# Causal mask folded into the stacked score operands, scores issued one step earlier, and weight and bias splitting moved from VectorE to ScalarE and GpSimd

A Trainium2 kernel in raw Bass, reviewed for correctness before it was run.

## The reference

~~~python
import numpy as np
import jax
import jax.numpy as jnp
def _softmax(x, axis=-1):
    return jax.nn.softmax(x, axis=axis)
def _gelu(x):
    return jax.nn.gelu(x, approximate=True)
def _silu(x):
    return jax.nn.silu(x)
def _sigmoid(x):
    return jax.nn.sigmoid(x)
def _layernorm(x, axis=-1, eps=1e-05):
    m = jnp.mean(x, axis=axis, keepdims=True)
    v = jnp.var(x, axis=axis, keepdims=True)
    return (x - m) / jnp.sqrt(v + eps)
def _scatter_add(tgt, idx, src, axis=0):
    return tgt.at[idx].add(src)
def _segment_sum(src, seg, n):
    return jax.ops.segment_sum(src, seg, n)
kernel_name = 'mk_flamingo_gated_d1_seqx_r4_f8da83'
def setup_inputs(seed: int=0):
    np.random.seed(seed)
    _w = jnp.asarray
    def _rec_inputs():
        import jax
        import jax.numpy as jnp
        _rk = jax.random.key(seed)
        x = 7.22e-05 + 1 * jax.random.normal(jax.random.fold_in(_rk, 1), (64, 128, 256), jnp.float32)
        _lenS = 128 - jax.random.randint(jax.random.fold_in(_rk, 7), (64,), 0, max(1, 128 // 4) + 1, jnp.int32)
        _lenS2 = 128 - jax.random.randint(jax.random.fold_in(_rk, 8), (64,), 0, max(1, 128 // 4) + 1, jnp.int32)
        _ctx_1024P = jax.random.normal(jax.random.fold_in(_rk, 11), (64, 16, 256), jnp.float32)
        _ctx_1024c = jax.random.dirichlet(jax.random.fold_in(_rk, 511), 0.3 * jnp.ones((16,), jnp.float32), (64, 128))
        _ctx_1024t = jnp.einsum('bsk,bkd->bsd', _ctx_1024c, _ctx_1024P)
        _ctx_1024t = _ctx_1024t * jax.lax.rsqrt(jnp.mean(jnp.square(_ctx_1024t)) + 1e-12) * 0.953939
        ctx_1024 = 4.13588e-05 + 0.999923 * (_ctx_1024t + 0.3 * jax.random.normal(jax.random.fold_in(_rk, 611), (64, 128, 256), jnp.float32))
        _g = jax.random.normal(jax.random.fold_in(_rk, 9001), (2, 1), jnp.float32)
        _g = jnp.sign(_g) * jnp.maximum(jnp.abs(_g), 1.0) + (_g == 0) * 1.0
        g_xattn = _g[0]
        g_ffn = _g[1]
        return (x, ctx_1024, g_xattn, g_ffn)
    x, ctx_1024, g_xattn, g_ffn = _rec_inputs()
    def _L0_xattn_setup():
        import jax, jax.numpy as jnp
        import numpy as np
        NUM_HEADS = 16
        key = jax.random.key(seed)
        kq, kk, kv = jax.random.split(key, 3)
        B, S, E = (4, 512, 256)
        Q = jax.random.normal(kq, (B, S, E), dtype=jnp.float32)
        K = jax.random.normal(kk, (B, S, E), dtype=jnp.float32)
        V = jax.random.normal(kv, (B, S, E), dtype=jnp.float32)
        return {'Q': Q, 'K': K, 'V': V}
    _L0_xattn_all = _L0_xattn_setup()
    _L0_xattn_in = {k: v for k, v in _L0_xattn_all.items() if k in ()}
    del _L0_xattn_all
    def _L0_ffn_setup():
        import jax, jax.numpy as jnp
        import numpy as np
        N_BLOCKS = 16
        BLOCK = 64
        TOP_K = N_BLOCKS // 4
        key = jax.random.key(seed)
        ks = jax.random.split(key, 7)
        D, H = (256, 1024)
        s = lambda k, shape, scale: jax.random.normal(k, shape, dtype=jnp.float32) * scale
        return {'x': s(ks[0], (4, 1024, D), 1.0), 'w_router': s(ks[1], (D, N_BLOCKS), 0.03), 'b_router': s(ks[2], (N_BLOCKS,), 0.01), 'w1': s(ks[3], (H, D), 0.03), 'b1': s(ks[4], (H,), 0.01), 'w2': s(ks[5], (D, H), 0.03), 'b2': s(ks[6], (D,), 0.01)}
    _L0_ffn_all = _L0_ffn_setup()
    _L0_ffn_in = {k: v for k, v in _L0_ffn_all.items() if k in ('w_router', 'b_router', 'w1', 'b1', 'w2', 'b2')}
    del _L0_ffn_all
    return {'x': x, 'ctx_1024': ctx_1024, 'g_xattn': g_xattn, 'g_ffn': g_ffn, 'L0_ffn_w_router': _L0_ffn_in['w_router'], 'L0_ffn_b_router': _L0_ffn_in['b_router'], 'L0_ffn_w1': _L0_ffn_in['w1'], 'L0_ffn_b1': _L0_ffn_in['b1'], 'L0_ffn_w2': _L0_ffn_in['w2'], 'L0_ffn_b2': _L0_ffn_in['b2']}
def reference(x, ctx_1024, g_xattn, g_ffn, L0_ffn_w_router, L0_ffn_b_router, L0_ffn_w1, L0_ffn_b1, L0_ffn_w2, L0_ffn_b2):
    import jax
    import jax.numpy as jnp
    def _L0_xattn_ref(Q, K, V):
        import jax, jax.numpy as jnp
        import numpy as np
        NUM_HEADS = 16
        B, S, E = Q.shape
        H = NUM_HEADS
        d_k = E // H
        q = Q.reshape(B, S, H, d_k).transpose(0, 2, 1, 3)
        k = K.reshape(B, S, H, d_k).transpose(0, 2, 1, 3)
        v = V.reshape(B, S, H, d_k).transpose(0, 2, 1, 3)
        scale = 1.0 / np.sqrt(d_k).astype(np.float32)
        scores = jnp.einsum('bhqd,bhkd->bhqk', q, k) * scale
        causal_mask = jnp.tril(jnp.ones((S, S), dtype=bool))
        scores = jnp.where(causal_mask, scores, jnp.finfo(scores.dtype).min)
        attn = jax.nn.softmax(scores, axis=-1)
        out = jnp.einsum('bhqk,bhkd->bhqd', attn, v)
        return out.transpose(0, 2, 1, 3).reshape(B, S, E)
    def _L0_ffn_ref(x, w_router, b_router, w1, b1, w2, b2):
        import jax, jax.numpy as jnp
        import numpy as np
        N_BLOCKS = 16
        BLOCK = 64
        TOP_K = N_BLOCKS // 4
        orig_shape = x.shape
        D = orig_shape[-1]
        xf = x.reshape(-1, D)
        prob = jax.nn.softmax(xf @ w_router + b_router, axis=-1)
        _, idx = jax.lax.top_k(prob, TOP_K)
        mask = (idx[:, :, None] == jnp.arange(N_BLOCKS)[None, None, :]).any(axis=1)
        mask = mask.astype(x.dtype)
        w1b = w1.reshape(N_BLOCKS, BLOCK, D)
        b1b = b1.reshape(N_BLOCKS, BLOCK)
        w2b = jnp.transpose(w2.reshape(D, N_BLOCKS, BLOCK), (1, 2, 0))
        h = jax.nn.relu(jnp.einsum('nd,ebd->neb', xf, w1b) + b1b[None])
        y = jnp.einsum('neb,ebd,ne->nd', h, w2b, mask)
        y = y + b2[None, :]
        return y.reshape(orig_shape)
    x = x + jnp.tanh(g_xattn[0]) * _L0_xattn_ref(_layernorm(x, axis=-1), ctx_1024, ctx_1024)
    x = x + jnp.tanh(g_ffn[0]) * _L0_ffn_ref(_layernorm(x, axis=-1), L0_ffn_w_router, L0_ffn_b_router, L0_ffn_w1, L0_ffn_b1, L0_ffn_w2, L0_ffn_b2)
    return x
_drawn_inputs = setup_inputs
def setup_inputs(seed=0):
    import zlib
    import numpy as np
    out = dict(_drawn_inputs(seed))
    spreads = {}
    factors = {'L0_ffn_b_router': 3.368, 'L0_ffn_b1': 22.703, 'L0_ffn_b2': 7.084}
    for name, (base, spread) in spreads.items():
        noise = np.random.default_rng([zlib.crc32(name.encode()), seed]).standard_normal(out[name].shape)
        drawn = base * np.exp(spread * noise) if base else spread * noise
        out[name] = jnp.asarray(drawn.astype(out[name].dtype))
    for name, factor in factors.items():
        out[name] = (out[name] * factor).astype(out[name].dtype)
    return out
~~~

## The kernel before

This version passed the check below.

Parts that the change does not touch are left out, as marked.

~~~python
from contextlib import ExitStack
import numpy as np
import concourse.bass as bass
from concourse import mybir
ALU = mybir.AluOpType
ACT = mybir.ActivationFunctionType
F32 = mybir.dt.float32
F32R = mybir.dt.float32r
BF16 = mybir.dt.bfloat16
AX_X = mybir.AxisListType.X
P = 128
HEADS = 16
SLOTS = 6
PARTS = 3
BANKS, BANK = 8, 512
GROUP = 4
PAIR = 2
PAD = 32
BLOCKS, TOP_K = 16, 4
LN_EPS = 1e-5
NEG = -(2.0 ** 126)
EXP_LOW = -87.33
TAKEN = -1.0e30
FILLER = 1.0e30
Q_SLOTS = {"high": slice(0, 3), "mid": slice(3, 6, 2), "low": slice(4, 5)}
K_SLOTS = {"high": slice(2, 5), "mid": slice(1, 6, 4), "low": slice(0, 1)}
LOAD_AHEAD = 5
FFN_LAG = 6
class Queue:
# ... lines 30 to 42 left out
    def wait(self, maker, *product):
        if self.engine is not None:
            self.wait_semaphore(maker.semaphore_of(), maker.number[product])
    def wait_semaphore(self, semaphore, value):
        if self.engine is not None and self.waited.get(semaphore.name, 0) < value:
            self.engine.wait_ge(semaphore, value)
            self.waited[semaphore.name] = value
    def settle(self):
        if self.count:
            self.wait_semaphore(self.done, self.count)
    def semaphore_of(self):
        return self.done
def build(nc, A_x, A_ctx, A_g_xattn, A_g_ffn, A_w_router, A_b_router, A_w1T, A_b1, A_w2T, A_b2, out):
    N, S, D = A_x.shape
    HID = A_w1T.shape[1]
    HD = D // HEADS
    BLOCK = HID // BLOCKS
    KC = D // P
    HC = HID // P
    STACK = SLOTS * HD
    GROUPS = N // GROUP
    HB = BANK // S
    TB = 2 * HB
    VW = HD + 1
    SCALE = float(HD) ** -0.5
    assert S == P and N % GROUP == 0 and HEADS // HB == 4 and STACK + PARTS <= P and HC == 8
    ctx = ExitStack()
    with ctx:
        def sb(name, shape, dt):
            return ctx.enter_context(nc.sbuf_tensor(name, shape, dt))
        def sem(name):
            return ctx.enter_context(nc.semaphore(name))
        banks = [ctx.enter_context(nc.psum_tensor(f"bank{i}", [P, BANK], F32)) for i in range(BANKS)]
# ... lines 76 to 83 left out
        br_all = sb("br_all", [P, BLOCKS], F32)
        w_router = sb("w_router", [P, KC, PAD], F32)
        w_stage = sb("w_stage", [P, KC * HID], F32)
        w1_high = sb("w1_high", [P, KC, HID], F32R)
        w1_low = sb("w1_low", [P, KC, HID], F32R)
        w2_high = sb("w2_high", [P, HC, D], F32R)
        w2_low = sb("w2_low", [P, HC, D], F32R)
        b1_row, b1_rest = (w_stage[0:1, n * HID:(n + 1) * HID] for n in range(2))
        b1_parts = sb("b1_parts", [1, PARTS, HID], BF16)
        select = sb("select", [P, GROUP, HID], BF16)
        XS, CS, GS, VS = 8, 4, 12, 4
        x_in = sb("x_in", [P, XS, D], F32)
        c_in = sb("c_in", [P, CS, D], F32)
        stats1 = sb("stats1", [P, 2, 6], F32)
# ... lines 98 to 133 left out
        top_rest = sb("top_rest", [P, GROUP, TOP_K], F32)
        unused = sb("unused", [P, GROUP, PAD], BF16)
        unusedT = sb("unusedT", [P, 2, S], BF16)
        h_high = sb("h_high", [P, HC, GROUP * S], F32R)
        h_low = sb("h_low", [P, HC, GROUP * S], F32R)
        y_out = sb("y_out", [P, 2, 2, D], F32)
        pe, act, dve, pool = (Queue() for _ in range(4))
        for queue, name in ((pe, "pe_done"), (act, "act_done"), (dve, "dve_done"), (pool, "pool_done")):
            queue.done = sem(name)
        sync = Queue()
        sync.done = sem("sync_done")
        x_landed = [sem(f"x_landed{i}") for i in range(XS // PAIR)]
        c_landed = [sem(f"c_landed{i}") for i in range(CS // PAIR)]
        gates_landed = sem("gates_landed")
        small_landed = sem("small_landed")
        w_landed = sem("w_landed")
        b1_landed = sem("b1_landed")
        max_landed = [sem(f"max_landed{i}") for i in range(2)]
        y_stored = [sem(f"y_stored{i}") for i in range(2)]
        def landed(semaphores, b):
            turn, n = divmod(b // PAIR, len(semaphores))
            return semaphores[n], 16 * (turn + 1)
        def heads_view(ap):
            return ap.rearrange("p (h d) -> p h d", d=HD)
        def ffn_phase(i):
            g, phase = divmod(i - FFN_LAG, GROUP)
            return (g, phase) if 0 <= g < GROUPS else (None, None)
        def router_group(i):
            b = i - 2
            return b // GROUP if 0 <= b < N and b % GROUP == GROUP - 1 else None
        FIRST, LAST = -3, GROUP * (GROUPS - 1) + FFN_LAG + 3
        ITERATIONS = range(FIRST, LAST + 1)
        bank_of = {}
        def tensor_program(q):
            ring = []
            def take(name, *freed_by):
# ... lines 170 to 174 left out
                return banks[n % BANKS]
            def mm(*product, **args):
                q.run(lambda e: e.matmul(**args), *product)
            def tr(out_, in_, identity, *product):
# ... lines 179 to 190 left out
            def scores(b):
                s = b % 2
                for u in range(HEADS // HB):
                    if u % 2 == 0:
                        q.wait(dve, "qT", b, u // 2)
                        q.wait(act, "kT", b, u // 2)
                    bank = take(("score", b, u), dve, "max", b, u)
                    mm(out=bank[:], lhsT=ident16[:], rhs=causal[:].rearrange("p h k -> p (h k)"),
                       start=True, stop=False)
                    for j in range(HB):
                        h = u * HB + j
                        cols = slice(h * S, (h + 1) * S)
                        last = ("score", b, u) if j == HB - 1 else ()
                        mm(*last, out=bank[:, j * S:(j + 1) * S], lhsT=qT[0:STACK, s, cols],
                           rhs=kT[0:STACK, s, cols], start=False, stop=j == HB - 1)
            def max_transposed(b):
                s = b % 2
                q.wait(dve, "max low", b)
                bank = take(("maxT", b), dve, "maxT", b)[:].bitcast(BF16)
                tr(bank[0:PARTS * HEADS, 0:S], max_parts[:, s].rearrange("p a h -> p (a h)"),
                   ident16[:], "maxT", b)
            def shifted_scores(b):
                s = b % 2
                q.wait_semaphore(max_landed[s], 16 * (b // 2 + 1))
                for u in range(HEADS // HB):
                    bank = take(("shifted", b, u), act, "exp", b, u)
                    for j in range(HB):
                        h = u * HB + j
                        cols = slice(h * S, (h + 1) * S)
                        last = ("shifted", b, u) if j == HB - 1 else ()
                        mm(*last, out=bank[:, j * S:(j + 1) * S], lhsT=kT[0:STACK + PARTS, s, cols],
                           rhs=qT[0:STACK + PARTS, s, cols], start=True, stop=True)
            def attention_out(b):
                s, vs = b % 2, b % VS
                bank = take(("oT", b), act, "oT", b)
                q.wait(pool, "v", b)
                for g in range(HEADS // HB):
                    q.wait(pool, "causal", b, g // 2)
                    for j in range(HB):
                        h = g * HB + j
                        last = ("oT", b) if h == HEADS - 1 else ()
# ... lines 232 to 234 left out
            def out_transposed(b):
                s = b % 2
                bank = take(("o", b), dve, "att", b)
                q.wait(act, "oT", b)
                for g in range(HEADS // HB):
                    last = ("o", b) if g == HEADS // HB - 1 else ()
# ... lines 241 to 248 left out
            def router_logits(g):
                bank = take(("logitT", g), act, "logitT", g)
                q.wait(act, "xT", g * GROUP + GROUP - 1)
                for c in range(KC):
                    for t in range(GROUP):
# ... lines 254 to 257 left out
            def logits_back(g):
                bank = take(("logit", g), dve, "logit", g)
                q.wait(act, "logitT", g)
                tr(bank[:, 0:P], logitT[:], ident[:], "logit", g)
            def unused_transposed(g):
                q.wait(dve, "unused", g)
                bank = take(("unusedT", g), dve, "unusedT", g)[:].bitcast(BF16)
                tr(bank[:, 0:S], unused[:].rearrange("p t e -> p (t e)"), ident16[:], "unusedT", g)
            def hidden(g, c):
                gs = g % 2
                cols = slice(c * P, (c + 1) * P)
                if c == 0:
                    q.wait(dve, "xT low", g * GROUP + GROUP - 1)
                    q.wait(dve, "w1 low")
                bank = take(("hidden", g, c), dve, "h low", g, c)
                for k in range(KC):
                    high, low = (t[:, gs, k].rearrange("p t s -> p (t s)") for t in (xT_high, xT_low))
                    mm(out=bank[:], lhsT=w1_high[:, k, cols], rhs=high, start=k == 0, stop=False)
                    mm(out=bank[:], lhsT=w1_high[:, k, cols], rhs=low, start=False, stop=False)
                    mm(out=bank[:], lhsT=w1_low[:, k, cols], rhs=high, start=False, stop=False)
                if c == 0:
                    q.wait(dve, "unusedT", g)
                    q.wait(pool, "select", GROUP - 1, 2)
                    q.wait_semaphore(b1_landed, 16 * GROUP)
                for t in range(GROUP):
                    last = ("hidden", g, c) if t == GROUP - 1 else ()
                    mm(*last, out=bank[:, t * S:(t + 1) * S], lhsT=select[:, t, cols],
                       rhs=unusedT[:, gs, :], start=False, stop=t == GROUP - 1)
            def ffn_out(g, t, half):
                if half == 0:
                    take(("ffn", g, t), dve, "y", g, t)
                bank = banks[bank_of[("ffn", g, t)]]
                toks = slice(t * S, (t + 1) * S)
                for c in range(half * HC // 2, (half + 1) * HC // 2):
                    q.wait(dve, "h low", g, c)
                    a, z = c == 0, c == HC - 1
                    last = ("ffn", g, t) if z else ()
                    mm(out=bank[:, 0:D], lhsT=h_high[:, c, toks], rhs=w2_high[:, c, :], start=a, stop=False)
                    mm(out=bank[:, 0:D], lhsT=h_high[:, c, toks], rhs=w2_low[:, c, :], start=False, stop=False)
                    mm(*last, out=bank[:, 0:D], lhsT=h_low[:, c, toks], rhs=w2_high[:, c, :],
                       start=False, stop=z)
            def ffn_piece(i, n):
                g, phase = ffn_phase(i)
                if g is None:
                    return
                if phase < 2:
                    hidden(g, phase * 4 + n)
                else:
                    ffn_out(g, (phase - 2) * 2 + n // 2, n % 2)
            q.wait(pool, "identities")
            for i in ITERATIONS:
                if 0 <= i < N:
                    if i == 0:
                        q.wait(pool, "causal mask")
                    scores(i)
                ffn_piece(i, 0)
                if 0 <= i - 2 < N:
                    x_transposed(i - 2)
                ffn_piece(i, 1)
                if 0 <= i < N:
                    max_transposed(i)
# ... lines 319 to 321 left out
                if g is not None:
                    if g == 0:
                        q.wait_semaphore(small_landed, 16 * (KC + 2))
                    router_logits(g)
                if 0 <= i + 1 < N:
                    stacks_transposed(i + 1)
                if g is not None:
                    logits_back(g)
                if 0 <= i - 1 < N:
                    out_transposed(i - 1)
                ffn_piece(i, 2)
                if g is not None:
                    unused_transposed(g)
                ffn_piece(i, 3)
                if 0 <= i < N:
                    shifted_scores(i)
        def scalar_program(q):
            def cast(stack, slots, source, s):
                n = len(range(*slots.indices(SLOTS)))
                q_in = heads_view(source).unsqueeze(2).to_broadcast([P, HEADS, n, HD])
                return lambda e: e.copy(stack[:, s, :, slots, :], q_in)
            def q_cast(b, part):
                s = b % 2
                if part == "high":
                    q.wait(dve, "qn", b)
                    if b >= 2:
                        q.wait(pe, "qT", b - 2, 1)
                    q.run(cast(q_stack, Q_SLOTS["high"], qn[:, s], s), "q high", b)
                else:
                    q.wait(dve, "q rest", b)
                    q.run(cast(q_stack, Q_SLOTS["mid"], q_rest[:, s], s), "q mid", b)
            def k_cast(b, part):
                s = b % 2
                if part == "high":
                    q.wait_semaphore(*landed(c_landed, b))
                    if b >= 2:
                        q.wait(pe, "kT", b - 2, 1)
                    q.run(cast(k_stack, K_SLOTS["high"], c_in[:, b % CS], s), "k high", b)
                else:
                    q.wait(pool, "k rest", b)
                    q.run(cast(k_stack, K_SLOTS["mid"], k_rest[:, s], s), "k mid", b)
            def exponentials(b):
# ... lines 364 to 372 left out
            def relu_high(g, c):
# ... lines 374 to 376 left out
                bank = banks[bank_of[("hidden", g, c)]]
                q.run(lambda e: e.activation(h_high[:, c, :], bank[:], ACT.Relu), "h high", g, c)
            def ffn_piece(i, n):
                g, phase = ffn_phase(i)
                if g is not None and phase < 2:
                    relu_high(g, phase * 4 + n)
            q.wait_semaphore(gates_landed, 32)
            q.run(lambda e: e.activation(tanh_g[:], gates[:], ACT.Tanh), "tanh")
            for i in ITERATIONS:
                if 0 <= i - 1 < N:
                    exponentials(i - 1)
                if 0 <= i + 2 < N:
                    k_cast(i + 2, "high")
                ffn_piece(i, 0)
                if 0 <= i - 2 < N:
                    b = i - 2
                    g, t = divmod(b, GROUP)
                    q.wait(pe, "xT", b)
                    if b >= GROUP:
                        q.wait(dve, "xT low", b - 1)
                        q.wait(pe, "logitT", g - 1)
                    bank = banks[bank_of[("xT", b)]]
# ... lines 399 to 414 left out
                if 0 <= i + 1 < N:
                    b = i + 1
                    for u in range(HEADS // TB):
                        q.wait(pe, "kT", b, u)
                        bank = banks[bank_of[("kT", b, u)]][0:STACK, :].bitcast(BF16)
                        q.run(lambda e: e.copy(kT[0:STACK, b % 2, u * TB * S:(u + 1) * TB * S], bank),
                              "kT", b, u)
                if 0 <= i + 2 < N:
                    q_cast(i + 2, "mid")
                ffn_piece(i, 2)
                ffn_piece(i, 3)
        def vector_program(q):
            def constants():
                q.run(lambda e: e.memset(w_router[:], 0.0), "w_router zero")
                q.run(lambda e: e.memset(half_power[:], -0.5), "half_power")
                for s in range(2):
                    q.run(lambda e: e.memset(kT[STACK:STACK + PARTS, s, :], 1.0))
                q.run(lambda e: e.memset(v_ones[:], 1.0), "v_ones")
                q.run(lambda e: e.memset(below[:, :, BLOCKS:], FILLER))
                q.run(lambda e: e.memset(chosen[:, :, TOP_K:], FILLER))
                q.run(lambda e: e.memset(unused[:], 0.0), "unused zero")
                q.wait(q, "unused zero")
                q.run(lambda e: e.memset(unused[:, :, BLOCKS:BLOCKS + PARTS], 1.0), "constants")
                q.wait(q, "constants")
            def stats_of(source, stats, mv, s, name, b):
                q.run(lambda e: e.bn_stats(stats[:, s, :], source), name + " stats", b)
                q.wait(q, name + " stats", b)
                q.run(lambda e: e.bn_aggr(mv[:, s, :], stats[:, s, :]), name + " mean", b)
            def layernorm_stats(b):
                q.wait_semaphore(*landed(x_landed, b))
                stats_of(x_in[:, b % XS, :], stats1, mv1, b % 2, "x", b)
            def normalised(b):
                s = b % 2
                q.wait(pool, "rstd1", b)
                q.run(lambda e: e.tensor_scalar(qn[:, s], x_in[:, b % XS, :], mv1[:, s, 0:1], rstd1[:, s],
                                                ALU.subtract, ALU.mult), "qn", b)
            def q_remainder(b):
                s = b % 2
                q.wait(act, "q high", b)
                q.run(lambda e: e.tensor_tensor(heads_view(q_rest[:, s]), heads_view(qn[:, s]),
                                                q_stack[:, s, :, 0, :], ALU.subtract), "q rest", b)
            def q_lowest(b):
                s = b % 2
                q.wait(act, "q mid", b)
                q.run(lambda e: e.tensor_tensor(q_stack[:, s, :, 4, :], heads_view(q_rest[:, s]),
                                                q_stack[:, s, :, 3, :], ALU.subtract), "q low", b)
            def row_maximum(b):
                s = b % 2
                for u in range(HEADS // HB):
                    q.wait(pe, "score", b, u)
                    bank = banks[bank_of[("score", b, u)]]
                    q.run(lambda e: e.tensor_reduce(
                        out=neg_max[:, s, u * HB:(u + 1) * HB], in_=bank[:].rearrange("p (h k) -> p h k", h=HB),
                        axis=AX_X, op=ALU.max, negate=True), "max", b, u)
            def maximum_parts(b):
                s = b % 2
                parts, rest = max_parts[:, s], max_rest[:, s]
                q.wait(q, "max", b, HEADS // HB - 1)
                if b >= 2:
                    q.wait(pe, "maxT", b - 2)
                q.run(lambda e: e.tensor_copy(parts[:, 0], neg_max[:, s]), "max high", b)
                q.wait(q, "max high", b)
                q.run(lambda e: e.tensor_tensor(rest[:, 0], neg_max[:, s], parts[:, 0], ALU.subtract), "max rest", b)
                q.wait(q, "max rest", b)
                q.run(lambda e: e.tensor_copy(parts[:, 1], rest[:, 0]), "max mid", b)
                q.wait(q, "max mid", b)
                q.run(lambda e: e.tensor_tensor(parts[:, 2], rest[:, 0], parts[:, 1], ALU.subtract), "max low", b)
            def maximum_rows(b):
                s = b % 2
                q.wait(pe, "maxT", b)
                if b >= 2:
                    q.wait_semaphore(max_landed[s], 16 * (b // 2))
                bank = banks[bank_of[("maxT", b)]][0:PARTS * HEADS, :].bitcast(BF16)
                q.run(lambda e: e.tensor_copy(maxT[:, s, :], bank[:, 0:S]), "maxT", b)
            def q_evacuated(b):
                s = b % 2
                if b >= 2:
                    q.wait(pe, "shifted", b - 2, HEADS // HB - 1)
                for u in range(HEADS // TB):
                    q.wait(pe, "qT", b, u)
                    bank = banks[bank_of[("qT", b, u)]][0:STACK, :].bitcast(BF16)
                    q.run(lambda e: e.tensor_copy(qT[0:STACK, s, u * TB * S:(u + 1) * TB * S], bank), "qT", b, u)
            def attention_added(b):
# ... lines 498 to 502 left out
                if b == 0:
                    q.wait(act, "tanh")
                q.run(lambda e: e.tensor_scalar(gain[:, s, 1], gain[:, s, 0], tanh_g[:, 0:1], None, ALU.mult),
                      "gain", b)
# ... lines 507 to 511 left out
                if b >= 2:
                    q.wait(pool, "x2 b2", b - 2)
                q.run(lambda e: e.tensor_tensor(x2[:, s], att[:], x_in[:, b % XS, :], ALU.add), "x2", b)
                q.wait(q, "x2", b)
                stats_of(x2[:, s], stats2, mv2, s, "x2", b)
            def normalised_again(b):
                s = b % 2
                q.wait(pool, "rstd2", b)
                if b >= 2:
                    q.wait(pe, "xT", b - 2)
                q.run(lambda e: e.tensor_scalar(xn[:, s], x2[:, s], mv2[:, s, 0:1], rstd2[:, s],
                                                ALU.subtract, ALU.mult), "xn", b)
            def x_parts(b):
                g, t = divmod(b, GROUP)
                gs = g % 2
                q.wait(act, "xT", b)
                if g >= 2 and t == 0:
                    q.wait(pe, "hidden", g - 2, HC - 1)
                q.run(lambda e: e.tensor_copy(xT_high[:, gs, :, t, :], xT[:, :, t, :]), "xT high", b)
                q.wait(q, "xT high", b)
                q.run(lambda e: e.tensor_tensor(xT_low[:, gs, :, t, :], xT[:, :, t, :],
                                                xT_high[:, gs, :, t, :].bitcast(F32), ALU.subtract), "xT low", b)
            def relu_low(g, c):
                q.wait(act, "h high", g, c)
                bank = banks[bank_of[("hidden", g, c)]]
                q.run(lambda e: e.scalar_tensor_tensor(h_low[:, c, :], bank[:], 0.0, h_high[:, c, :].bitcast(F32),
                                                       ALU.max, ALU.subtract), "h low", g, c)
            def finished(g, t):
# ... lines 540 to 542 left out
                if b % 2 == 0 and pair >= 2:
                    q.wait_semaphore(y_stored[pair % 2], 16 * (pair // 2))
                if b == 0:
                    q.wait(act, "tanh")
                q.wait(pool, "x2 b2", b)
                bank = banks[bank_of[("ffn", g, t)]]
                q.run(lambda e: e.scalar_tensor_tensor(y_out[:, pair % 2, b % 2, :], bank[:, 0:D], tanh_g[:, 1:2],
                                                       x2_b2[:, b % GS, :], ALU.mult, ALU.add), "y", g, t)
            def ffn_piece(i, n):
                g, phase = ffn_phase(i)
                if g is None:
# ... lines 554 to 558 left out
            def route(g):
                q.wait(pe, "logit", g)
                bank = banks[bank_of[("logit", g)]][:, 0:P].rearrange("p (t e) -> p t e", e=PAD)
                if g == 0:
                    q.wait_semaphore(small_landed, 16 * (KC + 2))
# ... lines 564 to 576 left out
                q.run(lambda e: e.tensor_scalar(below[:, :, 0:BLOCKS], shifted[:], EXP_LOW, None, ALU.max), "below", g)
                q.wait(q, "top rest", g)
                q.run(lambda e: e.tensor_scalar(chosen[:, :, 0:TOP_K], top_rest[:], EXP_LOW, None, ALU.max),
                      "chosen", g)
                q.wait(q, "chosen", g)
                for t in range(GROUP):
                    q.run(lambda e: e.match_replace(out=marked[:, t, :], in_to_replace=chosen[:, t, :],
                                                    in_values=below[:, t, :], imm_value=TAKEN), "marked", g, t)
                q.wait(q, "marked", g, GROUP - 1)
                q.run(lambda e: e.tensor_scalar(unused[:, :, 0:BLOCKS], marked[:, :, 0:BLOCKS], TAKEN, -1.0,
                                                ALU.is_equal, ALU.add), "unused", g)
            def split_weights(n):
                high, low, name = ((w1_high, w1_low, "w1"), (w2_high, w2_low, "w2"))[n]
                flat_high, flat_low = (t[:].rearrange("p c n -> p (c n)") for t in (high, low))
                q.wait_semaphore(w_landed, 16 * (n + 1))
                q.run(lambda e: e.tensor_copy(flat_high, w_stage[:]), name + " high")
                q.wait(q, name + " high")
                q.run(lambda e: e.tensor_tensor(flat_low, w_stage[:], flat_high.bitcast(F32), ALU.subtract),
                      name + " low")
            def split_b1():
                parts = b1_parts[:]
                q.wait_semaphore(w_landed, 16 * 3)
                q.run(lambda e: e.tensor_copy(parts[:, 0], b1_row), "b1 high")
                q.wait(q, "b1 high")
                q.run(lambda e: e.tensor_tensor(b1_rest, b1_row, parts[:, 0], ALU.subtract), "b1 rest")
                q.wait(q, "b1 rest")
                q.run(lambda e: e.tensor_copy(parts[:, 1], b1_rest), "b1 mid")
                q.wait(q, "b1 mid")
                q.run(lambda e: e.tensor_tensor(parts[:, 2], b1_rest, parts[:, 1], ALU.subtract), "b1 parts")
            constants()
            for b in range(min(1, N)):
                layernorm_stats(b)
            for i in ITERATIONS:
                if 0 <= i + 3 < N and i + 3 > 0:
                    layernorm_stats(i + 3)
                if 0 <= i + 2 < N:
                    normalised(i + 2)
                if 0 <= i < N:
                    row_maximum(i)
                    maximum_parts(i)
                if 0 <= i - 2 < N:
                    x_parts(i - 2)
                ffn_piece(i, 0)
                if 0 <= i + 2 < N:
                    q_remainder(i + 2)
# ... lines 622 to 630 left out
                    attention_added(i - 1)
                if 0 <= i + 2 < N:
                    q_lowest(i + 2)
                ffn_piece(i, 2)
                if 0 <= i - 1 < N:
                    normalised_again(i - 1)
                if g is not None:
                    q.wait(pe, "unusedT", g)
                    bank = banks[bank_of[("unusedT", g)]][:].bitcast(BF16)
                    q.run(lambda e: e.tensor_copy(unusedT[:, g % 2, :], bank[:, 0:S]), "unusedT", g)
                ffn_piece(i, 3)
                if i == 1:
                    q.wait_semaphore(small_landed, 16 * (KC + 2))
                    q.wait(act, "tanh")
                    q.run(lambda e: e.tensor_scalar(gated_b2[:], b2_all[:], tanh_g[:, 1:2], None, ALU.mult), "gated b2")
                if i in (2, 3):
                    split_weights(i - 2)
                if i == 4:
                    split_b1()
        def pool_program(q):
            def rstd(mv, ve, result, s, maker_name, name, b):
                q.wait(dve, maker_name, b)
                q.run(lambda e: e.tensor_scalar(ve[:, s], mv[:, s, 1:2], LN_EPS, None, ALU.add), name + " ve", b)
                q.wait(q, name + " ve", b)
                q.run(lambda e: e.tensor_tensor(result[:, s], ve[:, s], half_power[:], ALU.pow), name, b)
            def k_remainder(b):
                s = b % 2
                q.wait(act, "k high", b)
                q.run(lambda e: e.tensor_tensor(heads_view(k_rest[:, s]), heads_view(c_in[:, b % CS, :]),
                                                k_stack[:, s, :, 2, :], ALU.subtract), "k rest", b)
            def k_lowest(b):
                s = b % 2
                q.wait(act, "k mid", b)
                q.run(lambda e: e.tensor_tensor(k_stack[:, s, :, 0, :], heads_view(k_rest[:, s]),
                                                k_stack[:, s, :, 1, :], ALU.subtract), "k low", b)
            def values(b):
                q.wait_semaphore(*landed(c_landed, b))
# ... lines 668 to 673 left out
            def causal_weights(b):
                s = b % 2
                for half in range(2):
                    w = weights[:, s, half * 2 * HB:(half + 1) * 2 * HB, :]
                    q.wait(act, "exp", b, half * 2 + 1)
                    q.run(lambda e: e.affine_select(out=w, in_=w, compare_op=ALU.is_ge, fill=0.0, base=0,
                                                    pattern=[[0, 2 * HB], [1, S]], channel_multiplier=-1),
# ... lines 681 to 686 left out
            def causal_mask():
                q.run(lambda e: e.memset(causal[:], 0.0), "causal zero")
                q.wait(q, "causal zero")
                q.run(lambda e: e.affine_select(out=causal[:], in_=causal[:], compare_op=ALU.is_ge, fill=NEG,
                                                base=0, pattern=[[0, HB], [-1, S]], channel_multiplier=1),
                      "causal mask")
            def select_table(t):
# ... lines 694 to 696 left out
                q.run(lambda e: e.affine_select(out=rows, in_=rows, compare_op=ALU.is_ge, fill=0.0, base=0,
                                                pattern=[[1, HID]], channel_multiplier=-BLOCK), "select", t, 1)
                q.wait(q, "select", t, 1)
                q.run(lambda e: e.affine_select(out=rows, in_=rows, compare_op=ALU.is_ge, fill=0.0,
                                                base=BLOCK - 1, pattern=[[-1, HID]], channel_multiplier=BLOCK),
                      "select", t, 2)
            identity(ident16, "ident16")
            identity(ident, "identities")
            for i in ITERATIONS:
                if 0 <= i - 1 < N:
                    causal_weights(i - 1)
                if 0 <= i + 3 < N:
                    if i + 3 == 0:
                        q.wait(dve, "half_power")
                    rstd(mv1, ve1, rstd1, (i + 3) % 2, "x mean", "rstd1", i + 3)
                if 0 <= i + 2 < N:
# ... lines 713 to 715 left out
                if 0 <= i - 1 < N:
# ... lines 717 to 720 left out
                    if b >= GS:
                        q.wait(dve, "y", *divmod(b - GS, GROUP))
                    q.run(lambda e: e.tensor_tensor(x2_b2[:, b % GS, :], x2[:, b % 2], gated_b2[:], ALU.add),
                          "x2 b2", b)
# ... lines 725 to 727 left out
                    q.run(lambda e: e.memset(select[:], 0.0), "select zero")
                    q.wait(q, "select zero")
                if 0 <= i < GROUP:
                    q.settle()
                    select_table(i)
                    q.settle()
        def sync_program(q):
            def dma(semaphore, dst, src):
                q.run(lambda e: e.dma_start(dst, src).then_inc(semaphore, 16))
            def load(n):
                tiles = slice(n * PAIR, (n + 1) * PAIR)
                xs, cs = n % (XS // PAIR), n % (CS // PAIR)
                if n * PAIR >= CS:
                    b = n * PAIR - CS + PAIR - 1
                    q.wait(pool, "k rest", b)
                    q.wait(pool, "v", b)
                dma(c_landed[cs], c_in[:, cs * PAIR:(cs + 1) * PAIR, :], A_ctx[tiles].rearrange("b p d -> p b d"))
                if n * PAIR >= XS:
                    q.wait(dve, "x2", n * PAIR - XS + PAIR - 1)
                dma(x_landed[xs], x_in[:, xs * PAIR:(xs + 1) * PAIR, :], A_x[tiles].rearrange("b p d -> p b d"))
            load(0)
            dma(gates_landed, gates[:, 0:1], A_g_xattn.partition_broadcast(P))
            dma(gates_landed, gates[:, 1:2], A_g_ffn.partition_broadcast(P))
            dma(small_landed, b2_all[:], A_b2.partition_broadcast(P))
            dma(small_landed, br_all[:], A_b_router.partition_broadcast(P))
            q.wait(dve, "w_router zero")
            for c in range(KC):
                dma(small_landed, w_router[:, c, 0:BLOCKS], A_w_router[c * P:(c + 1) * P, :])
            load(1)
            dma(w_landed, w_stage[:].rearrange("p (c n) -> p c n", c=KC), A_w1T.rearrange("(c p) n -> p c n", p=P))
            for i in ITERATIONS:
                b = i + LOAD_AHEAD
                if b >= 2 * PAIR and b % PAIR == 0 and b < N:
                    load(b // PAIR)
                if i == 3:
                    q.wait(dve, "w1 low")
                    dma(w_landed, w_stage[:].rearrange("p (c n) -> p c n", c=HC),
                        A_w2T.rearrange("(c p) n -> p c n", p=P))
                if i == 4:
                    q.wait(dve, "w2 low")
                    dma(w_landed, b1_row, A_b1.rearrange("(o n) -> o n", o=1))
                if 0 <= i < N:
                    q.wait(dve, "maxT", i)
                    dma(max_landed[i % 2], qT[STACK:STACK + PARTS, i % 2, :], maxT[:, i % 2, :])
                if i == GROUP + 1:
                    q.wait(pool, "select", GROUP - 1, 2)
                    q.wait(dve, "b1 parts")
                    for t in range(GROUP):
                        row = PAD * t + BLOCKS
                        dma(b1_landed, select[row:row + PARTS, t, :], b1_parts[:].rearrange("o a n -> o (a n)"))
                g, phase = ffn_phase(i)
                if g is not None and phase >= 2:
                    t = (phase - 2) * 2
                    b = g * GROUP + t
                    q.wait(dve, "y", g, t + 1)
                    dma(y_stored[b // 2 % 2], out[b:b + 2].rearrange("b p d -> p b d"), y_out[:, b // 2 % 2])
            for n, semaphore in enumerate(y_stored):
                q.wait_semaphore(semaphore, 16 * len(range(n, N // 2, 2)))
# ... lines 786 to 797 left out
_INS = [("x", "x"), ("ctx", "ctx_1024"), ("g_xattn", "g_xattn"), ("g_ffn", "g_ffn"),
        ("w_router", "L0_ffn_w_router"), ("b_router", "L0_ffn_b_router"), ("w1T", "L0_ffn_w1"),
        ("b1", "L0_ffn_b1"), ("w2T", "L0_ffn_w2"), ("b2", "L0_ffn_b2")]
def kernel(**inputs):
# ... lines 802 to 805 left out
    for name, key in _INS:
# ... lines 807 to 809 left out
        args.append(nc.dram_tensor(f"in_{name}", a.shape, mybir.dt.from_np(a.dtype), kind="ExternalInput").ap())
    out = nc.dram_tensor("out_y", arrays["in_x"].shape, F32, kind="ExternalOutput").ap()
# ... lines 812 to 815 left out
~~~

## The change

The change shortens the tensor and vector critical paths. A constant row at `STACK` of `qT` and `kT` masks the upper-right 64×64 block inside the score matmul, so the identity-times-causal matmul only has to cover the two diagonal blocks. `scores(i + 1)` is issued before `shifted_scores(i)`, so the row maxima of the next batch can start earlier. The high/low splits of w1, w2 and b1 leave VectorE: ScalarE makes the rounded parts and GpSimd the remainders, in quarter pieces spread over iterations 0 to 5, with b1 staged in buffers that are idle that early.

~~~diff
--- before.py
+++ after.py
@@ -59,14 +59,16 @@
     BLOCK = HID // BLOCKS
     KC = D // P
     HC = HID // P
     STACK = SLOTS * HD
+    MAX_ROW = STACK + 1
+    HALF = S // 2
     GROUPS = N // GROUP
     HB = BANK // S
     TB = 2 * HB
     VW = HD + 1
     SCALE = float(HD) ** -0.5
-    assert S == P and N % GROUP == 0 and HEADS // HB == 4 and STACK + PARTS <= P and HC == 8
+    assert S == P and N % GROUP == 0 and HEADS // HB == 4 and MAX_ROW + PARTS <= P and HC == 8
     ctx = ExitStack()
     with ctx:
         def sb(name, shape, dt):
             return ctx.enter_context(nc.sbuf_tensor(name, shape, dt))
@@ -87,9 +89,8 @@
         w1_high = sb("w1_high", [P, KC, HID], F32R)
         w1_low = sb("w1_low", [P, KC, HID], F32R)
         w2_high = sb("w2_high", [P, HC, D], F32R)
         w2_low = sb("w2_low", [P, HC, D], F32R)
-        b1_row, b1_rest = (w_stage[0:1, n * HID:(n + 1) * HID] for n in range(2))
         b1_parts = sb("b1_parts", [1, PARTS, HID], BF16)
         select = sb("select", [P, GROUP, HID], BF16)
         XS, CS, GS, VS = 8, 4, 12, 4
         x_in = sb("x_in", [P, XS, D], F32)
@@ -136,8 +137,10 @@
         unusedT = sb("unusedT", [P, 2, S], BF16)
         h_high = sb("h_high", [P, HC, GROUP * S], F32R)
         h_low = sb("h_low", [P, HC, GROUP * S], F32R)
         y_out = sb("y_out", [P, 2, 2, D], F32)
+        b1_row = y_out[0:1].rearrange("p a b d -> p (a b d)")
+        b1_rest = x2_b2[0:1, 2 * GROUP:3 * GROUP, :].rearrange("p g d -> p (g d)")
         pe, act, dve, pool = (Queue() for _ in range(4))
         for queue, name in ((pe, "pe_done"), (act, "act_done"), (dve, "dve_done"), (pool, "pool_done")):
             queue.done = sem(name)
         sync = Queue()
@@ -154,8 +157,17 @@
             turn, n = divmod(b // PAIR, len(semaphores))
             return semaphores[n], 16 * (turn + 1)
         def heads_view(ap):
             return ap.rearrange("p (h d) -> p h d", d=HD)
+        def weight_pieces(i):
+            n, turn = divmod(i, 3)
+            if n not in (0, 1) or turn == 2:
+                return []
+            high, low = ((w1_high, w1_low), (w2_high, w2_low))[n]
+            high, low = (t[:].rearrange("p c n -> p (c n)") for t in (high, low))
+            size = KC * HID // 4
+            cols = [slice((2 * turn + m) * size, (2 * turn + m + 1) * size) for m in range(2)]
+            return [(f"w{n + 1}", 2 * turn + m, w_stage[:, c], high[:, c], low[:, c]) for m, c in enumerate(cols)]
         def ffn_phase(i):
             g, phase = divmod(i - FFN_LAG, GROUP)
             return (g, phase) if 0 <= g < GROUPS else (None, None)
         def router_group(i):
@@ -194,16 +206,19 @@
                     if u % 2 == 0:
                         q.wait(dve, "qT", b, u // 2)
                         q.wait(act, "kT", b, u // 2)
                     bank = take(("score", b, u), dve, "max", b, u)
-                    mm(out=bank[:], lhsT=ident16[:], rhs=causal[:].rearrange("p h k -> p (h k)"),
-                       start=True, stop=False)
                     for j in range(HB):
                         h = u * HB + j
                         cols = slice(h * S, (h + 1) * S)
-                        last = ("score", b, u) if j == HB - 1 else ()
-                        mm(*last, out=bank[:, j * S:(j + 1) * S], lhsT=qT[0:STACK, s, cols],
-                           rhs=kT[0:STACK, s, cols], start=False, stop=j == HB - 1)
+                        mm(out=bank[:, j * S:(j + 1) * S], lhsT=qT[0:MAX_ROW, s, cols],
+                           rhs=kT[0:MAX_ROW, s, cols], start=j == 0, stop=False)
+                    per_head = bank[:].rearrange("p (h k) -> p h k", k=S)
+                    for half in range(2):
+                        own = slice(half * HALF, (half + 1) * HALF)
+                        last = ("score", b, u) if half else ()
+                        mm(*last, out=per_head[own, :, own], lhsT=ident16[:, own], rhs=causal[:, :, own],
+                           start=False, stop=True, tile_position=(0, half * HALF))
             def max_transposed(b):
                 s = b % 2
                 q.wait(dve, "max low", b)
                 bank = take(("maxT", b), dve, "maxT", b)[:].bitcast(BF16)
@@ -217,10 +232,10 @@
                     for j in range(HB):
                         h = u * HB + j
                         cols = slice(h * S, (h + 1) * S)
                         last = ("shifted", b, u) if j == HB - 1 else ()
-                        mm(*last, out=bank[:, j * S:(j + 1) * S], lhsT=kT[0:STACK + PARTS, s, cols],
-                           rhs=qT[0:STACK + PARTS, s, cols], start=True, stop=True)
+                        mm(*last, out=bank[:, j * S:(j + 1) * S], lhsT=kT[0:MAX_ROW + PARTS, s, cols],
+                           rhs=qT[0:MAX_ROW + PARTS, s, cols], start=True, stop=True)
             def attention_out(b):
                 s, vs = b % 2, b % VS
                 bank = take(("oT", b), act, "oT", b)
                 q.wait(pool, "v", b)
@@ -267,9 +282,9 @@
                 gs = g % 2
                 cols = slice(c * P, (c + 1) * P)
                 if c == 0:
                     q.wait(dve, "xT low", g * GROUP + GROUP - 1)
-                    q.wait(dve, "w1 low")
+                    q.wait(pool, "w1 low", 3)
                 bank = take(("hidden", g, c), dve, "h low", g, c)
                 for k in range(KC):
                     high, low = (t[:, gs, k].rearrange("p t s -> p (t s)") for t in (xT_high, xT_low))
                     mm(out=bank[:], lhsT=w1_high[:, k, cols], rhs=high, start=k == 0, stop=False)
@@ -277,9 +292,9 @@
                     mm(out=bank[:], lhsT=w1_low[:, k, cols], rhs=high, start=False, stop=False)
                 if c == 0:
                     q.wait(dve, "unusedT", g)
                     q.wait(pool, "select", GROUP - 1, 2)
-                    q.wait_semaphore(b1_landed, 16 * GROUP)
+                    q.wait_semaphore(b1_landed, 16 * (1 + GROUP))
                 for t in range(GROUP):
                     last = ("hidden", g, c) if t == GROUP - 1 else ()
                     mm(*last, out=bank[:, t * S:(t + 1) * S], lhsT=select[:, t, cols],
                        rhs=unusedT[:, gs, :], start=False, stop=t == GROUP - 1)
@@ -287,8 +302,10 @@
                 if half == 0:
                     take(("ffn", g, t), dve, "y", g, t)
                 bank = banks[bank_of[("ffn", g, t)]]
                 toks = slice(t * S, (t + 1) * S)
+                if g == 0:
+                    q.wait(pool, "w2 low", 3)
                 for c in range(half * HC // 2, (half + 1) * HC // 2):
                     q.wait(dve, "h low", g, c)
                     a, z = c == 0, c == HC - 1
                     last = ("ffn", g, t) if z else ()
@@ -305,12 +322,8 @@
                 else:
                     ffn_out(g, (phase - 2) * 2 + n // 2, n % 2)
             q.wait(pool, "identities")
             for i in ITERATIONS:
-                if 0 <= i < N:
-                    if i == 0:
-                        q.wait(pool, "causal mask")
-                    scores(i)
                 ffn_piece(i, 0)
                 if 0 <= i - 2 < N:
                     x_transposed(i - 2)
                 ffn_piece(i, 1)
@@ -329,11 +342,16 @@
                     logits_back(g)
                 if 0 <= i - 1 < N:
                     out_transposed(i - 1)
                 ffn_piece(i, 2)
+                ffn_piece(i, 3)
                 if g is not None:
                     unused_transposed(g)
-                ffn_piece(i, 3)
+                if 0 <= i + 1 < N:
+                    if i + 1 == 0:
+                        q.wait(pool, "causal mask")
+                        q.wait(dve, "constants")
+                    scores(i + 1)
                 if 0 <= i < N:
                     shifted_scores(i)
         def scalar_program(q):
             def cast(stack, slots, source, s):
@@ -379,10 +397,18 @@
             def ffn_piece(i, n):
                 g, phase = ffn_phase(i)
                 if g is not None and phase < 2:
                     relu_high(g, phase * 4 + n)
-            q.wait_semaphore(gates_landed, 32)
-            q.run(lambda e: e.activation(tanh_g[:], gates[:], ACT.Tanh), "tanh")
+            def weights_high(i):
+                for name, m, stage, high, _ in weight_pieces(i):
+                    q.wait_semaphore(w_landed, 16 if name == "w1" else 32)
+                    q.run(lambda e: e.copy(high, stage), name + " high", m)
+                if i == 2:
+                    q.wait_semaphore(b1_landed, 16)
+                    q.run(lambda e: e.copy(b1_parts[:, 0], b1_row), "b1 high")
+                if i == 5:
+                    q.wait(pool, "b1 rest")
+                    q.run(lambda e: e.copy(b1_parts[:, 1], b1_rest), "b1 mid")
             for i in ITERATIONS:
                 if 0 <= i - 1 < N:
                     exponentials(i - 1)
                 if 0 <= i + 2 < N:
@@ -422,14 +448,21 @@
                 if 0 <= i + 2 < N:
                     q_cast(i + 2, "mid")
                 ffn_piece(i, 2)
                 ffn_piece(i, 3)
+                weights_high(i)
+                if i == 0:
+                    q.wait_semaphore(gates_landed, 32)
+                    q.run(lambda e: e.activation(tanh_g[:], gates[:], ACT.Tanh), "tanh")
         def vector_program(q):
             def constants():
                 q.run(lambda e: e.memset(w_router[:], 0.0), "w_router zero")
-                q.run(lambda e: e.memset(half_power[:], -0.5), "half_power")
-                for s in range(2):
-                    q.run(lambda e: e.memset(kT[STACK:STACK + PARTS, s, :], 1.0))
+                q.run(lambda e: e.memset(kT[STACK:MAX_ROW + PARTS, :, :], 1.0), "kT ones")
+                q.run(lambda e: e.memset(qT[STACK:MAX_ROW, :, :], 0.0), "qT zeros")
+                q.wait(q, "qT zeros")
+                per_head = [t[STACK:MAX_ROW].rearrange("p s (h t) -> p (s h) t", t=S) for t in (kT, qT)]
+                q.run(lambda e: e.memset(per_head[0][:, :, 0:HALF], 0.0))
+                q.run(lambda e: e.memset(per_head[1][:, :, 0:HALF], NEG))
                 q.run(lambda e: e.memset(v_ones[:], 1.0), "v_ones")
                 q.run(lambda e: e.memset(below[:, :, BLOCKS:], FILLER))
                 q.run(lambda e: e.memset(chosen[:, :, TOP_K:], FILLER))
                 q.run(lambda e: e.memset(unused[:], 0.0), "unused zero")
@@ -584,32 +617,14 @@
                                                     in_values=below[:, t, :], imm_value=TAKEN), "marked", g, t)
                 q.wait(q, "marked", g, GROUP - 1)
                 q.run(lambda e: e.tensor_scalar(unused[:, :, 0:BLOCKS], marked[:, :, 0:BLOCKS], TAKEN, -1.0,
                                                 ALU.is_equal, ALU.add), "unused", g)
-            def split_weights(n):
-                high, low, name = ((w1_high, w1_low, "w1"), (w2_high, w2_low, "w2"))[n]
-                flat_high, flat_low = (t[:].rearrange("p c n -> p (c n)") for t in (high, low))
-                q.wait_semaphore(w_landed, 16 * (n + 1))
-                q.run(lambda e: e.tensor_copy(flat_high, w_stage[:]), name + " high")
-                q.wait(q, name + " high")
-                q.run(lambda e: e.tensor_tensor(flat_low, w_stage[:], flat_high.bitcast(F32), ALU.subtract),
-                      name + " low")
-            def split_b1():
-                parts = b1_parts[:]
-                q.wait_semaphore(w_landed, 16 * 3)
-                q.run(lambda e: e.tensor_copy(parts[:, 0], b1_row), "b1 high")
-                q.wait(q, "b1 high")
-                q.run(lambda e: e.tensor_tensor(b1_rest, b1_row, parts[:, 0], ALU.subtract), "b1 rest")
-                q.wait(q, "b1 rest")
-                q.run(lambda e: e.tensor_copy(parts[:, 1], b1_rest), "b1 mid")
-                q.wait(q, "b1 mid")
-                q.run(lambda e: e.tensor_tensor(parts[:, 2], b1_rest, parts[:, 1], ALU.subtract), "b1 parts")
-            constants()
-            for b in range(min(1, N)):
-                layernorm_stats(b)
+            q.run(lambda e: e.memset(half_power[:], -0.5), "half_power")
             for i in ITERATIONS:
-                if 0 <= i + 3 < N and i + 3 > 0:
+                if 0 <= i + 3 < N:
                     layernorm_stats(i + 3)
+                if i == FIRST:
+                    constants()
                 if 0 <= i + 2 < N:
                     normalised(i + 2)
                 if 0 <= i < N:
                     row_maximum(i)
@@ -633,21 +648,17 @@
                     q_lowest(i + 2)
                 ffn_piece(i, 2)
                 if 0 <= i - 1 < N:
                     normalised_again(i - 1)
+                ffn_piece(i, 3)
                 if g is not None:
                     q.wait(pe, "unusedT", g)
                     bank = banks[bank_of[("unusedT", g)]][:].bitcast(BF16)
                     q.run(lambda e: e.tensor_copy(unusedT[:, g % 2, :], bank[:, 0:S]), "unusedT", g)
-                ffn_piece(i, 3)
                 if i == 1:
                     q.wait_semaphore(small_landed, 16 * (KC + 2))
                     q.wait(act, "tanh")
                     q.run(lambda e: e.tensor_scalar(gated_b2[:], b2_all[:], tanh_g[:, 1:2], None, ALU.mult), "gated b2")
-                if i in (2, 3):
-                    split_weights(i - 2)
-                if i == 4:
-                    split_b1()
         def pool_program(q):
             def rstd(mv, ve, result, s, maker_name, name, b):
                 q.wait(dve, maker_name, b)
                 q.run(lambda e: e.tensor_scalar(ve[:, s], mv[:, s, 1:2], LN_EPS, None, ALU.add), name + " ve", b)
@@ -699,8 +710,19 @@
                 q.wait(q, "select", t, 1)
                 q.run(lambda e: e.affine_select(out=rows, in_=rows, compare_op=ALU.is_ge, fill=0.0,
                                                 base=BLOCK - 1, pattern=[[-1, HID]], channel_multiplier=BLOCK),
                       "select", t, 2)
+            def weights_low(i):
+                for name, m, stage, high, low in weight_pieces(i):
+                    q.wait(act, name + " high", m)
+                    q.run(lambda e: e.tensor_tensor(low, stage, high.bitcast(F32), ALU.subtract), name + " low", m)
+                if i == 4:
+                    q.wait(act, "b1 high")
+                    q.run(lambda e: e.tensor_tensor(b1_rest, b1_row, b1_parts[:, 0], ALU.subtract), "b1 rest")
+                if i == 5:
+                    q.wait(act, "b1 mid")
+                    q.run(lambda e: e.tensor_tensor(b1_parts[:, 2], b1_rest, b1_parts[:, 1], ALU.subtract),
+                          "b1 parts")
             identity(ident16, "ident16")
             identity(ident, "identities")
             for i in ITERATIONS:
                 if 0 <= i - 1 < N:
@@ -730,8 +752,9 @@
                 if 0 <= i < GROUP:
                     q.settle()
                     select_table(i)
                     q.settle()
+                weights_low(i)
         def sync_program(q):
             def dma(semaphore, dst, src):
                 q.run(lambda e: e.dma_start(dst, src).then_inc(semaphore, 16))
             def load(n):
@@ -749,8 +772,9 @@
             dma(gates_landed, gates[:, 0:1], A_g_xattn.partition_broadcast(P))
             dma(gates_landed, gates[:, 1:2], A_g_ffn.partition_broadcast(P))
             dma(small_landed, b2_all[:], A_b2.partition_broadcast(P))
             dma(small_landed, br_all[:], A_b_router.partition_broadcast(P))
+            dma(b1_landed, b1_row, A_b1.rearrange("(o n) -> o n", o=1))
             q.wait(dve, "w_router zero")
             for c in range(KC):
                 dma(small_landed, w_router[:, c, 0:BLOCKS], A_w_router[c * P:(c + 1) * P, :])
             load(1)
@@ -758,21 +782,18 @@
             for i in ITERATIONS:
                 b = i + LOAD_AHEAD
                 if b >= 2 * PAIR and b % PAIR == 0 and b < N:
                     load(b // PAIR)
-                if i == 3:
-                    q.wait(dve, "w1 low")
+                if i == 2:
+                    q.wait(pool, "w1 low", 3)
                     dma(w_landed, w_stage[:].rearrange("p (c n) -> p c n", c=HC),
                         A_w2T.rearrange("(c p) n -> p c n", p=P))
-                if i == 4:
-                    q.wait(dve, "w2 low")
-                    dma(w_landed, b1_row, A_b1.rearrange("(o n) -> o n", o=1))
                 if 0 <= i < N:
                     q.wait(dve, "maxT", i)
-                    dma(max_landed[i % 2], qT[STACK:STACK + PARTS, i % 2, :], maxT[:, i % 2, :])
+                    dma(max_landed[i % 2], qT[MAX_ROW:MAX_ROW + PARTS, i % 2, :], maxT[:, i % 2, :])
                 if i == GROUP + 1:
                     q.wait(pool, "select", GROUP - 1, 2)
-                    q.wait(dve, "b1 parts")
+                    q.wait(pool, "b1 parts")
                     for t in range(GROUP):
                         row = PAD * t + BLOCKS
                         dma(b1_landed, select[row:row + PARTS, t, :], b1_parts[:].rearrange("o a n -> o (a n)"))
                 g, phase = ffn_phase(i)
~~~

## The check

The check is the build for the chip, then a run in the instruction-level simulator with its race detector on. The run must end, and the outputs must be finite and agree with the reference within bounds. The ways it can end:

A. it passes
B. a data race: two accesses to the same memory (SBUF, PSUM or DRAM) that nothing orders, a PSUM bank conflict among them
C. a semaphore race: a wait that different increments can meet, or an increment or clear that is not ordered with a wait and can change what the wait sees
D. deadlock or hang: instructions wait on each other for ever, whether the build finds the cycle, the simulator stops, or the run times out
E. NaN or inf turns up in an output or on the way
F. wrong values: finite, but they differ from the reference by more than the check allows
G. a read of memory that was never written or still holds another tile's data, or an access out of bounds
H. the build refuses the kernel: no space, an operand or instruction that the hardware rules do not allow, or a check of the builder such as low-precision accumulation
I. the chip stops the program with an error

## The review, before the run

**Mask algebra.** `kT` row 96 is 1.0, then 0 for k<64. `qT` row 96 is 0, then NEG for q<64. The product is NEG only for q<64, k≥64, and zero in the other three blocks. The diagonal blocks get `causal` through `ident16[:, own]`, so no element receives NEG twice and -2^126 stays finite in fp32 and exact in bf16. In `shifted_scores` the extra row drives those exponentials to 0, which `affine_select` would write anyway. The maximum rows move to 97..99 in the DMA, in `kT` ones and in the contraction range alike.

**PSUM bits.** `start=j == 0` has M=128, so it clears the 2 KiB bank on all four quadrants (the Trainium skill, "PSUM — Partial Sum Buffer"). Heads 1 to 3 then overwrite on clear bits. The two half matmuls add where all bits are set. Shapes agree: out [64,4,64], rhs [128,4,64], column tiles 0 and 64. The waited product is the last matmul, and both halves carry `stop=True`, covering all quadrants.

**Constant rows.** The overlapping memsets are separated by `q.wait(q, "qT zeros")`, which also covers "kT ones". The start partition is 96. Evacuations write only `0:STACK`, so row 96 survives. PE waits for "constants" before `scores(0)`.

**Reordered scores.** `scores(i+1)` needs qT and kT of i+1, both made in iteration i of DVE and ACT.
- The takes just before it are stacks, o and ffn pieces, so the banks it reuses (oT, maxT, stacks) are freed in iteration i.
- The first eight takes of iteration i+1 wait for max(i+1,0..3) and exp(i,0..3). These come early in the DVE and ACT iterations, before anything that needs PE's iteration i+1.
- At start-up the ring gives st(0), sc(0), maxT(0), st(1), sc(1), sh(0). sc(1,3) waits for maxT(0), which is earlier work.
- qT and kT slots still alternate. The rewrite of slot b%2 follows shifted(b-2), which follows scores(b-2).
- The router iteration ends with unusedT, sc, sh; sh(3) waits for the unusedT copy, with no later PE work in its path.

**Weight pieces.** Python's `divmod(-3, 3)` gives n=-1, so negative iterations yield nothing. i=0,1 give w1 pieces 0..3 and i=3,4 give w2 pieces 0..3. Sync overwrites `w_stage` at i=2 after `q.wait(pool, "w1 low", 3)`, and Pool waited for ACT on every piece. w_landed reaches 16, then 32, and ACT waits for 16 and 32. PE waits for "w1 low" 3 and, for g=0, "w2 low" 3.

**b1 staging.** `b1_row` is 2·2·256=1024 floats of `y_out`; its last reader is Pool at i=4. The first "y" write is at i=8, when DVE has already waited for rstd1(10), made by Pool in iteration 7. `b1_rest` is slots 8..11 of `x2_b2`, first used for b=8 at i=9. Its readers finish at i=5, and Pool waited for "b1 mid". Pool's own read after write passes through ACT's wait on "b1 rest".

**b1_landed.** One DMA plus four makes 80, matching `16 * (1 + GROUP)`. The four are issued after "b1 parts", hence after ACT's wait for 16, so no other increment can meet that wait.

**Cycles through sync.** Sync at i=2 waits for the end of Pool iteration 1, and at i=5 for the end of Pool iteration 5. Those depend on ACT iterations 1 and 5, which need nothing from later sync steps.

**tanh.** It now ends ACT iteration 0. Its first readers run in DVE iteration 1 with `q.wait(act, "tanh")`. "half_power" is set before the DVE loop, and Pool waits for it.

**Least trust.** GpSimd now writes F32R (`w1_low`, `w2_low`), which no shown Pool instruction did before; an operand check could object. Next is the declared height of `qT` and `kT`, which is not shown and must be at least 100 partitions. The explicit slices `0:STACK + PARTS` in the old code suggest a full 128. Third is the simulator's view of a second `stop` in one bank.

Chances: A 80%, B 4%, C 1%, D 4%, E 1%, F 3%, G 2%, H 5%, I 0%.
Forecast: A.

## The result

The version passed the check.

## Why

The check passed. No earlier try and no run with a part left out is shown, so the account below rests on the code. Every slip named below is marked "not run".

**Mask arithmetic.** `kT` row 96 holds 0 for k<64 and 1 elsewhere. `qT` row 96 holds `NEG` for q<64 and 0 elsewhere. Their product is `NEG` only in the upper-right 64×64 block, and `causal` masks the two diagonal blocks. The lower-left block needs no mask.

**Row numbers.** The maximum rows moved together in three places:
- the ones in `kT[STACK:MAX_ROW + PARTS, :, :]`;
- the DMA into `qT[MAX_ROW:MAX_ROW + PARTS, i % 2, :]`;
- the contraction `0:MAX_ROW + PARTS`.

Had the DMA kept `STACK`, it would have overwritten the mask row and left row 99 unwritten but read (not run).

**PSUM bits.** `start=j == 0` clears the whole bank on all four quadrants, because that matmul writes 128 partitions (the Trainium skill, "PSUM — Partial Sum Buffer"). Heads 1 to 3 overwrite on clear bits, and the two half-height mask matmuls then add. On a chip, with `start=True` on every head, the last clear would have made the mask overwrite the diagonal blocks of heads 0 to 2 (not run). The product sits on the last matmul through `last = ("score", b, u) if half else ()`, so `row_maximum` waits for both halves.

**Scores issued earlier.** `scores(i + 1)` needs `qT` and `kT` of i+1, whose transposes PE issues earlier in the same iteration. Two slots suffice: `kT` of b is copied after `q.wait(pe, "kT", b, u)`, and PE issues that transpose after `shifted_scores(b - 2)`. `q_evacuated` waits for `"shifted", b - 2` directly. The next eight bank takes need max(i+1) and exp(i), which come early in the following DVE and ACT iterations.

**Weights.** `weight_pieces` is non-empty only for i = 0, 1, 3 and 4. Sync refills `w_stage` at i=2 after `q.wait(pool, "w1 low", 3)`. Pool waited for ACT on each piece, so that one wait covers both readers. The same chain keeps the second `w_landed` increment behind ACT's wait for 16. A wait on `"w1 low", 1` would have let the DMA overwrite pieces still being read (not run).

**b1 staging.** `b1_row` borrows 1024 floats of `y_out`. ACT reads it at i=2 and Pool at i=4. The first `"y"` write is at i=8. Its own `q.wait(pool, "x2 b2", b)` does not order it after those reads: for b=0 to 3 that Pool work is in iterations 1 to 4, before Pool's read of `b1_row` at the end of iteration 4. DVE has by i=8 also waited for `"rstd1"` of b=10, made in Pool iteration 7, after that read and after Pool's wait for ACT's `"b1 high"`. `b1_rest` uses slots 8 to 11 of `x2_b2`, first needed at i=9, and its readers finish at i=5. Pool reads its own `b1_rest` only after ACT's `"b1 mid"`, which waited for `"b1 rest"`.

**b1_landed.** One load and four copies give 80, the value in `16 * (1 + GROUP)`. Keeping `16 * GROUP` would have let PE start with 16 of the 80 increments outstanding (not run).

**Not settled.** The bodies of `take` and `run`, DVE's `ffn_piece` and some declarations are left out. The pass shows they fit, not why. It gives neither the error margin nor any gain in speed.

## On a chip

The tile positions 0 and 64 match the output's start partitions, and different column tiles may write disjoint partitions of one bank (the Trainium skill, "TensorE: Matmul & The Clock Gate" and "PSUM — Partial Sum Buffer"). How silicon rounds float32r values that GpSimd writes, and whether it keeps a -2^126 product through the bfloat16 path, rests on nothing shown. The speed gain was not measured.

## The review in hindsight

The forecast of A was right. What decided it was following each borrowed buffer to its next owner with iteration numbers. Examples are `b1_row` read until i=4 against the first `"y"` at i=8, and `w_stage` refilled at i=2 only after the fourth `"w1 low"` piece.

The start-up bank count (st(0), sc(0), maxT(0), st(1), sc(1)) and the count of 80 on `b1_landed` answered one deadlock question and one semaphore question by arithmetic. The split of the mask into one row product and two diagonal blocks answered the main wrong-value question.

For `b1_row`, the review chose the `"rstd1"` wait for b=10 as the ordering edge, not the nearer `"x2 b2"` wait of b=0. That choice matters: Pool made the latter in iteration 1, before its read of `b1_row`.

The place it trusted least, GpSimd writing float32r, was accepted by the build. The declared height of `qT`, which it could not see, must be at least 100 partitions. No real flaw stands out.

## What to carry to other kernels

When a change borrows an idle buffer for staging, find the wait that orders the next owner's first write after the last staging read. Check that the awaited work comes late enough in its queue, because the nearest wait may be too early. When a constant row enters a stacked contraction, check every range, DMA destination and fill that counts from the old row. When the opening matmul of a PSUM group changes, check that every quadrant the group writes is still cleared first, and that no later matmul clears the bits of sums that are still to be added to.
